# A change to a kernel

A Trainium2 kernel in raw Bass for eight cores. Each change is traced through the code before it is run; then its result is given, and at the end why.

## The inputs

The reference program's inputs, by name, type and shape, before any split over the cores:

~~~text
L0_attn_x: float32 [8, 2048, 1024]
L0_attn_fwd_a_logit: float32 [1024]
L0_attn_fwd_Wx: float32 [1024, 1024]
L0_attn_fwd_bx: float32 [1024]
L0_attn_fwd_Wgx: float32 [1024, 1024]
L0_attn_fwd_bgx: float32 [1024]
L0_attn_fwd_Wga: float32 [1024, 1024]
L0_attn_fwd_bga: float32 [1024]
L0_attn_fwd_Wo: float32 [1024, 1024]
L0_attn_fwd_bo: float32 [1024]
L0_attn_bwd_a_logit: float32 [1024]
L0_attn_bwd_Wx: float32 [1024, 1024]
L0_attn_bwd_bx: float32 [1024]
L0_attn_bwd_Wgx: float32 [1024, 1024]
L0_attn_bwd_bgx: float32 [1024]
L0_attn_bwd_Wga: float32 [1024, 1024]
L0_attn_bwd_bga: float32 [1024]
L0_attn_bwd_Wo: float32 [1024, 1024]
L0_attn_bwd_bo: float32 [1024]
L0_attn_ld_W: float32 [1024, 1024]
L0_attn_ld_b: float32 [1024]
L0_ffn_weights: float32 [1024, 1024]
L0_ffn_scale: float32 [1024]
L0_ffn_bias: float32 [1024]
~~~

## The kernel

This version passes the check below.

~~~python
import numpy as np
import concourse.bass as bass
import concourse.mybir as mybir
from concourse.bass_utils import run_bass_kernel_spmd
F32 = mybir.dt.float32
BF16 = mybir.dt.bfloat16
AF = mybir.ActivationFunctionType
ALU = mybir.AluOpType
D = 1024
S = 2048
B = 8
CH = 8
NT = 4
EPS = 1e-5
VEC_NAMES = ["af", "ab", "bxf", "bxb", "bgxf", "bgxb", "bgaf", "bgab",
             "bof", "bob"]
VCOL = {n: i * 8 for i, n in enumerate(VEC_NAMES)}
W_NAMES = ["Wxf", "Wxb", "Wgxf", "Wgxb", "Wgaf", "Wgab", "Wof", "Wob", "Wld", "Wffn"]
PLAN = [("L", t) for t in range(4)]
for q in range(1, 4):
    for g in range(4):
        PLAN += [("W", q, 2 * g), ("W", q, 2 * g + 1), ("F", 4 * q - 4 + g)]
    PLAN += [("L", 4 * q + t) for t in range(4)]
LAST = list(range(12, 16))
PLAN += [("F", t) for t in LAST]
FIN = {t: t - 4 for t in range(4, 16)}
def build_program():
    nc = bass.Bass("TRN2", target_bir_lowering=False)
    x_hbm = nc.dram_tensor("x", [128, 4 * 4096], F32, kind="ExternalInput")
    xt_hbm = nc.dram_tensor("xt", [S, D], F32, kind="ExternalInput")
    rows_hbm = nc.dram_tensor("rows", [3, D], F32, kind="ExternalInput")
    w_hbm = {}
    for wn in W_NAMES:
        w_hbm[wn] = nc.dram_tensor(wn, [128, CH * D], F32, kind="ExternalInput")
    vecs_hbm = nc.dram_tensor("vecs", [128, 8 * len(VEC_NAMES)], F32, kind="ExternalInput")
    out_hbm = nc.dram_tensor("out", [S, D], F32, kind="ExternalOutput")
    A1 = nc.alloc_sbuf_tensor("A1", [128, 16384], BF16)
    A2 = nc.alloc_sbuf_tensor("A2", [128, 16384], BF16)
    A3 = nc.alloc_sbuf_tensor("A3", [128, 16384], BF16)
    A4 = nc.alloc_sbuf_tensor("A4", [128, 16384], BF16)
    A5 = nc.alloc_sbuf_tensor("A5", [128, 16384], BF16)
    SL = nc.alloc_sbuf_tensor("SL", [128, 4096], BF16)
    WO = nc.alloc_sbuf_tensor("WO", [128, 16384], BF16)
    ldb_sb = nc.alloc_sbuf_tensor("ldb_sb", [128, 1024], F32)
    wt_sb = nc.alloc_sbuf_tensor("wt_sb", [128, 512], F32)
    stat_sb = nc.alloc_sbuf_tensor("stat_sb", [128, 2 * 16 * 5], F32)
    vecs_sb = nc.alloc_sbuf_tensor("vecs_sb", [128, 8 * len(VEC_NAMES)], F32)
    dvec_sb = nc.alloc_sbuf_tensor("dvec_sb", [128, 48], F32)
    ps = nc.alloc_psum_tensor("ps", [128, 4096], F32)
    def f32v(arena, byte_off, n):
        return arena.ap()[:, byte_off // 2: byte_off // 2 + 2 * n].bitcast(F32)
    def vcol(nm, o):
        return vecs_sb[:, VCOL[nm] + o: VCOL[nm] + o + 1]
    def bank(b, n=1):
        return ps.ap()[:, b * 512:(b + n) * 512]
    def wtile(base_ap, o, k):
        return base_ap[:, o * 1024 + k * 128: o * 1024 + (k + 1) * 128]
    def slab(wn, o):
        return w_hbm[wn].ap()[:, o * 1024:(o + 1) * 1024]
    def pair(ap2):
        return ap2.rearrange("p (c t) -> p c t", c=2)
    eps_ap = dvec_sb[:, 40:41]
    xp_ap = [f32v(A5, 4096 * i, 1024) for i in range(8)]
    xg3 = A1.ap().rearrange("p (k t) -> p k t", k=CH)
    gx_ap = [f32v(A4, 0, 2048), f32v(A5, 0, 2048)]
    ga_ap = [f32v(A4, 8192, 2048), f32v(A5, 8192, 2048)]
    ab_ap = [f32v(A4, 16384, 2048), f32v(A5, 16384, 2048)]
    slab_ap = [SL.ap()[:, i * 1024:(i + 1) * 1024] for i in range(4)]
    wof, wob = WO.ap()[:, 0:8192], WO.ap()[:, 8192:16384]
    wld = A3.ap()[:, 0:8192]
    def rowslab(base, k):
        return base[:, k * 1024:(k + 1) * 1024]
    def wsg(k):
        return (A4 if k < 4 else A5).ap()[:, 12288 + (k % 4) * 1024: 12288 + (k % 4 + 1) * 1024]
    def xf(i):
        return f32v(SL, (i % 2) * 4096, 1024) if i in (2, 3) else f32v(A4, (i % 2) * 4096, 1024)
    def g2(k):
        return A5.ap()[:, k * 512:(k + 1) * 512]
    def xr(t):
        return f32v(A4, 8192 + (t % 4) * 4096, 1024)
    def x1(t):
        base = A5.ap()[:, 4096:8192] if t < 12 else A2.ap()[:, 0:4096]
        return base[:, (t % 4) * 1024:(t % 4 + 1) * 1024]
    def x1t(q):
        base = A5.ap()[:, 8192:12288] if q < 3 else A2.ap()[:, 4096:8192]
        return base.rearrange("p (k t) -> p k t", k=CH)
    def ff(t):
        if t >= 12:
            return f32v(A1, (t - 12) * 4096, 1024)
        return f32v(SL, (t % 4) * 4096, 1024) if t % 4 < 2 else f32v(A3, 8192 + (t % 4) * 4096, 1024)
    fsc_row, fbi_row = f32v(A3, 24576, 1024), f32v(A3, 28672, 1024)
    def stat(norm, t, j):
        c = (norm * 16 + t) * 5 + j
        return stat_sb[:, c:c + 1]
    def tokens(hbm, t):
        return hbm.ap()[t * 128:(t + 1) * 128, :]
    TILES = [it for it in PLAN if it[0] != "W"]
    def tile_pair(it):
        return bank(4 + 2 * (TILES.index(it) % 2), 2)
    sem = nc.alloc_semaphore
    d_vecs = sem("d_vecs")
    d_xp = [sem(f"d_xp{i}") for i in range(8)]
    d_xp0b = sem("d_xp0b")
    d_wx = [sem(f"d_wx{i}") for i in range(16)]
    d_slab = [sem(f"d_slab{i}") for i in range(4)]
    d_wo = [sem(f"d_wo{i}") for i in range(16)]
    d_wld = [sem(f"d_wld{i}") for i in range(8)]
    d_wt = sem("d_wt")
    d_xf = [sem(f"d_xf{i}") for i in range(4)]
    d_xr = [sem(f"d_xr{i}") for i in range(4)]
    d_rows = [sem(f"d_rows{i}") for i in range(3)]
    d_x1t = [sem(f"d_x1t{i}") for i in range(4)]
    d_out = [sem(f"d_out{i}") for i in range(4)]
    d_last = [sem(f"d_last{i}") for i in range(len(LAST))]
    s_const = sem("s_const")
    s_ae = sem("s_ae")
    s_dvec = sem("s_dvec")
    s_warm = sem("s_warm")
    s_gelu = sem("s_gelu")
    s_p2 = sem("s_p2")
    s_xb = sem("s_xb")
    s_gx = sem("s_gx")
    s_ga = sem("s_ga")
    s_sig = sem("s_sig")
    s_a = sem("s_a")
    s_asq = sem("s_asq")
    s_t = sem("s_t")
    s_gxx = sem("s_gxx")
    s_xin = sem("s_xin")
    s_scan = sem("s_scan")
    s_sgn = sem("s_sgn")
    s_rows = sem("s_rows")
    s_wo = sem("s_wo")
    s_u = sem("s_u")
    s_g2 = sem("s_g2")
    s_xx = sem("s_xx")
    s_ld = sem("s_ld")
    s_r1 = sem("s_r1")
    s_sq1 = sem("s_sq1")
    s_m1 = sem("s_m1")
    s_var1 = sem("s_var1")
    s_ln1 = sem("s_ln1")
    s_rstd1 = sem("s_rstd1")
    s_x1 = sem("s_x1")
    s_ff = sem("s_ff")
    s_fs = sem("s_fs")
    s_fb = sem("s_fb")
    s_rl = sem("s_rl")
    s_r2 = sem("s_r2")
    s_sq2 = sem("s_sq2")
    s_m2 = sem("s_m2")
    s_var2 = sem("s_var2")
    s_ln2 = sem("s_ln2")
    s_rstd2 = sem("s_rstd2")
    s_nm2 = sem("s_nm2")
    s_o = sem("s_o")
    def store(e, t):
        e.wait_ge(s_o, t + 1)
        e.dma_start(tokens(out_hbm, t), ff(t)).then_inc(d_last[t - LAST[0]] if t in LAST else d_out[t % 4], 16)
    def load_xf(e, i):
        if i in (2, 3):
            e.wait_ge(s_gx, 16)
            e.wait_ge(s_ga, 16)
        if i >= 4:
            e.wait_ge(s_u, 2 * i - 6 if i < 6 else 2 * i - 2)
        e.dma_start(xf(i), x_hbm.ap()[:, i * 1024:(i + 1) * 1024]).then_inc(d_xf[i if i < 4 else i % 2], 16)
    def load_xr(e, t):
        e.dma_start(xr(t), tokens(xt_hbm, t)).then_inc(d_xr[t % 4], 16)
    def sync_program(e):
        x0 = x_hbm.ap()[:, 0:1024]
        e.dma_start(xp_ap[0][:, 0:512], x0[:, 0:512]).then_inc(d_xp[0], 16)
        e.dma_start(xp_ap[0][:, 512:1024], x0[:, 512:1024]).then_inc(d_xp0b, 16)
        for j in range(1, 16):
            if j == 4:
                e.wait_ge(d_wx[5], 16)
            if j >= 8:
                e.wait_ge(s_gelu, j - 6)
            e.dma_start(xp_ap[j % 8], x_hbm.ap()[:, j * 1024:(j + 1) * 1024]).then_inc(d_xp[j % 8], 16)
        e.dma_start(ldb_sb[:], row(0)).then_inc(d_rows[0], 16)
        for n in range(16):
            if n > 0:
                e.wait_ge(s_sgn, n)
            e.dma_start(wt_sb[:], w_hbm["Wffn"].ap()[:, n * 512:(n + 1) * 512]).then_inc(d_wt, 16)
        e.wait_ge(s_scan, 15)
        for i in range(4):
            load_xf(e, i)
        load_xr(e, 0)
        e.wait_ge(d_wld[4], 16)
        for t in range(1, 4):
            load_xr(e, t)
        load_xf(e, 4)
        load_xf(e, 5)
        e.wait_ge(s_gxx, 16)
        e.dma_start(fsc_row, row(1)).then_inc(d_rows[1], 16)
        e.dma_start(fbi_row, row(2)).then_inc(d_rows[2], 16)
        for t in range(16):
            e.wait_ge(s_x1, t + 1)
            if 4 <= t < 12:
                e.wait_ge(s_ff, t - 3)
            if t >= 12:
                e.wait_ge(s_wo, 32)
            e.dma_start_transpose(x1t(t // 4)[:, :, (t % 4) * 128:(t % 4 + 1) * 128], x1(t)
                                  ).then_inc(d_x1t[t % 4], 16)
            if t < 12:
                load_xr(e, t + 4)
            if t % 4 == 3:
                for i in range(t + 3, min(t + 7, 16)):
                    load_xf(e, i)
        for t in LAST:
            store(e, t)
        for i in range(len(LAST)):
            e.wait_ge(d_last[i], 16)
    def row(j):
        return bass.AP(rows_hbm, j * D, [[0, 128], [1, D]])
    def gpsimd_program(e):
        for k in range(CH):
            e.dma_start(A4.ap()[:, k * 1024:(k + 1) * 1024], slab("Wxf", k)).then_inc(d_wx[k], 16)
        e.wait_ge(d_xp[5], 32)
        for oc in range(CH):
            e.dma_start(A4.ap()[:, 8192 + oc * 1024: 8192 + (oc + 1) * 1024], slab("Wxb", oc)
                        ).then_inc(d_wx[8 + oc], 16)
        for n in range(16):
            o = n % CH
            names = ("Wgxf", "Wgaf") if n < 8 else ("Wgxb", "Wgab")
            if n >= 2:
                e.wait_ge(s_gx, n - 1)
            e.dma_start(slab_ap[n % 2], slab(names[0], o)).then_inc(d_slab[n % 2], 16)
            if n >= 2:
                e.wait_ge(s_ga, n - 1)
            e.dma_start(slab_ap[2 + n % 2], slab(names[1], o)).then_inc(d_slab[2 + n % 2], 16)
            e.dma_start(WO.ap()[:, n * 1024:(n + 1) * 1024], slab("Wof" if n < 8 else "Wob", o)
                        ).then_inc(d_wo[n], 16)
        e.wait_ge(s_ga, 16)
        e.wait_ge(s_gxx, 12)
        for k in range(CH):
            e.dma_start(rowslab(wld, k), slab("Wld", k)).then_inc(d_wld[k], 16)
        for t in range(LAST[0]):
            store(e, t)
        for i in range(4):
            e.wait_ge(d_out[i], 48)
    def tensor_program(e):
        def fwd(q, o, k):
            return e.matmul(bank(o), A4.ap()[:, k * 1024 + o * 128: k * 1024 + (o + 1) * 128],
                            A1.ap()[:, k * 2048 + q * 512: k * 2048 + (q + 1) * 512],
                            start=k == 0, stop=k == CH - 1)
        for k in range(6):
            e.wait_ge(s_gelu, [1, 2, 3, 3, 4, 4][k])
            e.wait_ge(d_wx[k], 16)
            for o in range(CH):
                fwd(0, o, k)
        e.wait_ge(s_gelu, 5)
        for o in range(CH):
            for k in range(6, CH):
                if o == 0:
                    e.wait_ge(d_wx[k], 16)
                mm = fwd(0, o, k)
            mm.then_inc(s_p2, 1)
        for k in range(6):
            if k % 2 == 0:
                e.wait_ge(s_gelu, 6 + k // 2)
            for o in range(4):
                if k == 0:
                    e.wait_ge(s_xb, o + 1)
                fwd(1, o, k)
        e.wait_ge(s_gelu, 9)
        for o in range(4):
            for k in range(6, CH):
                mm = fwd(1, o, k)
            mm.then_inc(s_p2, 1)
        for q in range(1, 4):
            for o in range(4 if q == 1 else 0, CH):
                e.wait_ge(s_xb, 8 * (q - 1) + o + 1)
                for k in range(CH):
                    if o == 0 and k % 2 == 0:
                        e.wait_ge(s_gelu, 4 * q + k // 2 + 2)
                    mm = fwd(q, o, k)
                mm.then_inc(s_p2, 1)
        for o in range(CH):
            e.wait_ge(d_wx[8 + o], 16)
            for q in range(4):
                u = 32 + 4 * o + q
                e.wait_ge(s_xb, u - 7)
                for k in range(CH):
                    mm = e.matmul(bank(u % 8), wtile(A4.ap()[:, 8192:16384], o, k),
                                  A1.ap()[:, k * 2048 + q * 512: k * 2048 + (q + 1) * 512],
                                  start=k == 0, stop=k == CH - 1)
                mm.then_inc(s_p2, 1)
        for n in range(16):
            xb = A2 if n < CH else A3
            for g in range(2):
                if n == 0:
                    e.wait_ge(s_xb, 60 + 4 * g)
                else:
                    e.wait_ge(s_sig, 2 * (n - 1) + g + 1)
                e.wait_ge(d_slab[2 * g + n % 2], 16 * (n // 2 + 1))
                for k in range(CH):
                    for t in range(NT):
                        mm = e.matmul(bank(4 * g + t), slab_ap[2 * g + n % 2][:, k * 128:(k + 1) * 128],
                                      xb.ap()[:, k * 2048 + t * 512: k * 2048 + (t + 1) * 512],
                                      start=k == 0, stop=k == CH - 1)
                mm.then_inc(s_ga if g else s_gx, 1)
        def hcol(arena, q, k):
            return arena.ap()[:, k * 2048 + q * 512: k * 2048 + (q + 1) * 512]
        e.wait_ge(s_scan, 8)
        for o in range(CH):
            e.wait_ge(s_sig, 31 + o // 4)
            e.wait_ge(d_wo[o], 16)
            for k in range(CH):
                e.matmul(bank(o), wtile(wof, o, k), hcol(A1, 0, k), start=k == 0, stop=False)
        for o in range(CH):
            e.wait_ge(d_wo[8 + o], 16)
            for k in range(CH):
                if o == 0:
                    e.wait_ge(s_scan, 8 + k + 1)
                mm = e.matmul(bank(o), wtile(wob, o, k), hcol(A2, 0, k), start=False, stop=k == CH - 1)
            mm.then_inc(s_wo, 1)
        def pair_free(it):
            i = TILES.index(it)
            if i < 2:
                e.wait_ge(s_g2, 6 + 2 * i)
            else:
                before = TILES[i - 2]
                e.wait_ge(s_r1 if before[0] == "L" else s_fs, before[1] + 1)
        def tile_matmuls(it, lhs, rhs, k):
            for h in range(2):
                mm = e.matmul(tile_pair(it)[:, h * 512:(h + 1) * 512], lhs, rhs[:, h * 512:(h + 1) * 512],
                              start=k == 0, stop=k == CH - 1)
            return mm
        for it in PLAN:
            if it[0] == "W":
                q, o = it[1], it[2]
                e.wait_ge(s_g2, 8 * q + o - 3 if o >= 4 else 8 * (q - 1) + o + 5)
                for k in range(CH):
                    e.matmul(bank(o % 4), wtile(wof, o, k), hcol(A1, q, k), start=k == 0, stop=False)
                for k in range(CH):
                    mm = e.matmul(bank(o % 4), wtile(wob, o, k), hcol(A2, q, k), start=False, stop=k == CH - 1)
                mm.then_inc(s_wo, 1)
            elif it[0] == "L":
                t = it[1]
                q, c = t // 4, (t % 4) * 128
                pair_free(it)
                for k in range(CH):
                    if c == 0:
                        e.wait_ge(s_g2, 8 * q + k + 1)
                    if t == 0:
                        e.wait_ge(d_wld[k], 16)
                    mm = tile_matmuls(it, g2(k)[:, c:c + 128], rowslab(wld, k), k)
                mm.then_inc(s_ld, 1)
            else:
                t = it[1]
                q, c = t // 4, (t % 4) * 128
                pair_free(it)
                e.wait_ge(d_x1t[t % 4], 16 * (q + 1))
                if t == 0:
                    e.wait_ge(s_sgn, 16)
                for k in range(CH):
                    mm = tile_matmuls(it, x1t(q)[:, k, c:c + 128], wsg(k), k)
                mm.then_inc(s_ff, 1)
    def scalar_program(e):
        e.dma_start(vecs_sb[:], vecs_hbm.ap()).then_inc(d_vecs, 16)
        e.wait_ge(s_const, 3)
        e.activation(dvec_sb[:, 43:44], dvec_sb[:, 42:43], AF.Gelu_apprx_tanh).then_inc(s_warm, 1)
        e.wait_ge(d_xp[0], 16)
        e.activation(xg3[:, 0, 0:512], xp_ap[0][:, 0:512], AF.Gelu_apprx_tanh).then_inc(s_gelu, 1)
        e.wait_ge(d_xp0b, 16)
        e.activation(xg3[:, 1, 0:512], xp_ap[0][:, 512:1024], AF.Gelu_apprx_tanh).then_inc(s_gelu, 1)
        for j in range(1, 16):
            q, c = j // 4, 2 * (j % 4)
            e.wait_ge(d_xp[j % 8], 16 * (j // 8 + 1))
            e.activation(xg3[:, c:c + 2, q * 512:(q + 1) * 512], pair(xp_ap[j % 8]), AF.Gelu_apprx_tanh
                         ).then_inc(s_gelu, 1)
        e.wait_ge(d_vecs, 16)
        e.activation(dvec_sb[:, 0:8], vecs_sb[:, VCOL["af"]:VCOL["af"] + 8], AF.Sigmoid).then_inc(s_ae, 1)
        e.activation(dvec_sb[:, 8:16], vecs_sb[:, VCOL["ab"]:VCOL["ab"] + 8], AF.Sigmoid).then_inc(s_ae, 1)
        for n in range(16):
            o, p = n % CH, n % 2
            e.wait_ge(s_gx, n + 1)
            if n >= 2:
                e.wait_ge(s_scan, n - 1)
            e.activation(gx_ap[p], bank(0, 4), AF.Sigmoid, bias=vcol("bgxf" if n < CH else "bgxb", o)
                         ).then_inc(s_sig, 1)
            e.wait_ge(s_ga, n + 1)
            e.activation(ga_ap[p], bank(4, 4), AF.Sigmoid, bias=vcol("bgaf" if n < CH else "bgab", o)
                         ).then_inc(s_sig, 1)
            e.wait_ge(s_a, n + 1)
            e.activation(ga_ap[p], ab_ap[p], AF.Square).then_inc(s_asq, 1)
            e.wait_ge(s_asq, n + 1)
            e.activation(ga_ap[p], ga_ap[p], AF.Sqrt, bias=1.0, scale=-1.0).then_inc(s_t, 1)
        def gelu_u(q, o):
            if q > 0 and o == 0:
                e.wait_ge(s_ld, 4 * q)
            e.wait_ge(s_u, 8 * q + o + 1)
            e.activation(g2(o), bank(o if q == 0 else o % 4), AF.Gelu_apprx_tanh, bias=dvec_sb[:, 16 + o:17 + o]
                         ).then_inc(s_g2, 1)
        def square1(t):
            e.wait_ge(s_r1, t + 1)
            if 4 <= t < 12:
                e.wait_ge(s_sq2, t - 3)
            if t >= 12:
                e.wait_ge(s_wo, 32)
            e.activation(x1(t), xr(t), AF.Square, scale=1.0 / 32, accum_out=stat(0, t, 1)).then_inc(s_sq1, 1)
        def rstd1(t):
            e.wait_ge(s_var1, t + 1)
            e.activation(stat(0, t, 4), stat(0, t, 3), AF.Ln, bias=eps_ap, scale=-1.0).then_inc(s_ln1, 1)
            e.wait_ge(s_ln1, t + 1)
            e.activation(stat(0, t, 4), stat(0, t, 4), AF.Exp, scale=-0.5).then_inc(s_rstd1, 1)
        def relu(t):
            e.wait_ge(s_fb, t + 1)
            e.activation(ff(t), ff(t), AF.Relu).then_inc(s_rl, 1)
        def square2(t):
            e.wait_ge(s_r2, t + 1)
            e.activation(x1(t), ff(t), AF.Square, bias=dvec_sb[:, 41:42], scale=1.0 / 32,
                         accum_out=stat(1, t, 1)).then_inc(s_sq2, 1)
        def rstd2(t):
            e.wait_ge(s_var2, t + 1)
            e.activation(stat(1, t, 4), stat(1, t, 3), AF.Ln, bias=eps_ap, scale=-1.0).then_inc(s_ln2, 1)
            e.wait_ge(s_ln2, t + 1)
            e.activation(stat(1, t, 4), stat(1, t, 4), AF.Exp, scale=-0.5).then_inc(s_rstd2, 1)
        def apply2(t):
            e.wait_ge(s_nm2, t + 1)
            e.activation(ff(t), ff(t), AF.Identity, bias=stat(1, t, 2), scale=stat(1, t, 4)).then_inc(s_o, 1)
        for o in range(CH):
            gelu_u(0, o)
        owed = None
        for it in PLAN:
            t = it[1]
            if it[0] == "W":
                gelu_u(it[1], it[2])
            elif it[0] == "L":
                square1(t)
            if owed is not None:
                square2(owed)
                owed = None
            if it[0] == "L":
                rstd1(t)
                if t in FIN:
                    rstd2(FIN[t])
                if t % 4 > 0 and t - 1 in FIN:
                    apply2(FIN[t - 1])
                if t % 4 == 3 and t in FIN:
                    apply2(FIN[t])
            if it[0] == "F":
                relu(t)
                owed = t
                if t - 1 in LAST:
                    rstd2(t - 1)
                if t - 2 in LAST:
                    apply2(t - 2)
        square2(LAST[-1])
        apply2(LAST[-2])
        rstd2(LAST[-1])
        apply2(LAST[-1])
    def vector_program(e):
        e.memset(eps_ap, EPS).then_inc(s_const, 1)
        e.memset(dvec_sb[:, 41:42], -100.0 / 32).then_inc(s_const, 1)
        e.memset(dvec_sb[:, 42:43], 0.0).then_inc(s_const, 1)
        e.wait_ge(d_vecs, 16)
        e.tensor_add(dvec_sb[:, 16:24], vecs_sb[:, VCOL["bof"]:VCOL["bof"] + 8],
                     vecs_sb[:, VCOL["bob"]:VCOL["bob"] + 8]).then_inc(s_dvec, 1)
        e.wait_ge(s_dvec, 1)
        e.tensor_scalar_mul(dvec_sb[:, 16:24], dvec_sb[:, 16:24], 0.5).then_inc(s_dvec, 1)
        e.wait_ge(s_dvec, 2)
        e.wait_ge(s_const, 3)
        for u in range(64):
            if u < 32:
                xb, q, o, bias = A2, u // 8, u % 8, "bxf"
            else:
                xb, q, o, bias = A3, u % 4, (u - 32) // 4, "bxb"
            e.wait_ge(s_p2, u + 1)
            e.tensor_scalar_add(xb.ap()[:, o * 2048 + q * 512: o * 2048 + (q + 1) * 512], bank(u % 8),
                                vcol(bias, o)).then_inc(s_xb, 1)
        e.wait_ge(s_xb, 64)
        e.wait_ge(s_ae, 2)
        for n in range(16):
            d, o, p = n // CH, n % CH, n % 2
            e.wait_ge(s_sig, 2 * n + 2)
            if n >= 2:
                e.wait_ge(s_scan, n - 1)
            e.tensor_single_scalar(ab_ap[p], ga_ap[p], dvec_sb[:, 8 * d + o: 8 * d + o + 1], ALU.mult
                                   ).then_inc(s_a, 1)
            e.tensor_mul(gx_ap[p], gx_ap[p], (A2 if d == 0 else A3).ap()[:, o * 2048:(o + 1) * 2048]
                         ).then_inc(s_gxx, 1)
            e.wait_ge(d_wt, 16 * (n + 1))
            e.tensor_scalar(wsg(n // 2)[:, (n % 2) * 512:(n % 2 + 1) * 512], wt_sb[:], 0.0, 0.5,
                            ALU.is_ge, ALU.subtract).then_inc(s_sgn, 1)
            e.wait_ge(s_gxx, n + 1)
            e.wait_ge(s_t, n + 1)
            e.tensor_mul(gx_ap[p], gx_ap[p], ga_ap[p]).then_inc(s_xin, 1)
            e.wait_ge(s_xin, n + 1)
            hv = (A1 if d == 0 else A2).ap()[:, o * 2048:(o + 1) * 2048]
            if d == 0:
                e.tensor_tensor_scan(hv, ab_ap[p], gx_ap[p], 0.0, ALU.mult, ALU.add).then_inc(s_scan, 1)
            else:
                e.tensor_tensor_scan(hv[:, ::-1], ab_ap[p][:, ::-1], gx_ap[p][:, ::-1], 0.0,
                                     ALU.mult, ALU.add).then_inc(s_scan, 1)
        def mix(q, o):
            i = 4 * q + o // 2
            e.wait_ge(s_wo, 8 * q + o + 1)
            e.wait_ge(d_xf[i if i < 4 else i % 2], 16 if i < 4 else 16 * (i // 2))
            b = bank(o if q == 0 else o % 4)
            e.scalar_tensor_tensor(b, b, 0.5, xf(i)[:, (o % 2) * 512:(o % 2 + 1) * 512], ALU.mult, ALU.add
                                   ).then_inc(s_u, 1)
        def residual(t):
            e.wait_ge(d_xr[t % 4], 16 * (t // 4 + 1))
            e.scalar_tensor_tensor(xr(t), xr(t), 2.0, ldb_sb[:], ALU.mult, ALU.add).then_inc(s_xx, 1)
        def res1(t):
            e.wait_ge(s_xx, t + 1)
            e.wait_ge(s_ld, t + 1)
            e.scalar_tensor_tensor(xr(t), tile_pair(("L", t)), 1.0, xr(t), ALU.mult, ALU.add,
                                   accum_out=stat(0, t, 0)).then_inc(s_r1, 1)
        def mean1(t):
            e.wait_ge(s_r1, t + 1)
            e.tensor_scalar_mul(stat(0, t, 2), stat(0, t, 0), 1.0 / D).then_inc(s_m1, 1)
        def var1(t):
            e.wait_ge(s_sq1, t + 1)
            e.wait_ge(s_m1, t + 1)
            e.scalar_tensor_tensor(stat(0, t, 3), stat(0, t, 2), stat(0, t, 2), stat(0, t, 1),
                                   ALU.mult, ALU.subtract).then_inc(s_var1, 1)
        def apply1(t):
            e.wait_ge(s_rstd1, t + 1)
            e.tensor_scalar(x1(t), xr(t), stat(0, t, 2), stat(0, t, 4), ALU.subtract, ALU.mult).then_inc(s_x1, 1)
        def scaled(t):
            e.wait_ge(s_ff, t + 1)
            if 4 <= t < 12:
                e.wait_ge(d_out[t % 4], 16 * (t // 4))
            e.tensor_tensor(ff(t), tile_pair(("F", t)), fsc_row, ALU.mult).then_inc(s_fs, 1)
        def biased(t):
            e.wait_ge(s_fs, t + 1)
            e.tensor_tensor(ff(t), ff(t), fbi_row, ALU.add).then_inc(s_fb, 1)
        def res2(t):
            e.wait_ge(s_rl, t + 1)
            e.scalar_tensor_tensor(ff(t), ff(t), 200.0, x1(t), ALU.min, ALU.add, accum_out=stat(1, t, 0)
                                   ).then_inc(s_r2, 1)
            e.wait_ge(s_r2, t + 1)
            e.tensor_scalar(stat(1, t, 2), stat(1, t, 0), 1.0 / D, -100.0, ALU.mult, ALU.add).then_inc(s_m2, 1)
        def var2(t):
            e.wait_ge(s_sq2, t + 1)
            e.wait_ge(s_m2, t + 1)
            e.scalar_tensor_tensor(stat(1, t, 3), stat(1, t, 2), stat(1, t, 2), stat(1, t, 1),
                                   ALU.mult, ALU.subtract).then_inc(s_var2, 1)
        def nmean2(t):
            e.wait_ge(s_rstd2, t + 1)
            e.scalar_tensor_tensor(stat(1, t, 2), stat(1, t, 0), -1.0 / D, stat(1, t, 4), ALU.mult, ALU.mult
                                   ).then_inc(s_nm2, 1)
        def rows_ready():
            e.wait_ge(d_rows[1], 16)
            e.tensor_scalar_mul(fsc_row, fsc_row, 2.0).then_inc(s_rows, 1)
            e.wait_ge(d_rows[2], 16)
            e.tensor_scalar_add(fbi_row, fbi_row, 100.0).then_inc(s_rows, 1)
            e.wait_ge(s_rows, 2)
        for o in range(CH):
            mix(0, o)
        e.wait_ge(d_rows[0], 16)
        residual(0)
        owed = None
        for it in PLAN:
            t = it[1]
            if it[0] == "W":
                q, o = it[1], it[2]
                mix(q, o)
                if owed is not None:
                    res2(owed)
                    owed = None
                if o % 2 == 1:
                    residual(4 * q + o // 2)
            elif it[0] == "L":
                res1(t)
                if t % 4 > 0:
                    apply1(t - 1)
                if owed is not None:
                    res2(owed)
                    owed = None
                if t in FIN:
                    var2(FIN[t])
                if t % 4 > 0 and t - 1 in FIN:
                    nmean2(FIN[t - 1])
                mean1(t)
                if t < 3:
                    residual(t + 1)
                var1(t)
                if t % 4 == 3:
                    apply1(t)
                    if t in FIN:
                        nmean2(FIN[t])
                if t == 3:
                    rows_ready()
            else:
                scaled(t)
                if owed is not None:
                    res2(owed)
                biased(t)
                if t - 1 in LAST:
                    var2(t - 1)
                if t - 2 in LAST:
                    nmean2(t - 2)
                owed = t
        res2(LAST[-1])
        nmean2(LAST[-2])
        var2(LAST[-1])
        nmean2(LAST[-1])
    with nc.Block() as block:
        @block.tensor
        def _(e):
            tensor_program(e)
        @block.vector
        def _(e):
            vector_program(e)
        @block.scalar
        def _(e):
            scalar_program(e)
        @block.sync
        def _(e):
            sync_program(e)
        @block.gpsimd
        def _(e):
            gpsimd_program(e)
    nc.finalize()
    return nc
_NC_CACHE = {}
def _blocked(w):
    return np.ascontiguousarray(
        w.reshape(8, 128, 8, 128).transpose(1, 2, 0, 3).reshape(128, 8192))
def _by_rows(w):
    return np.ascontiguousarray(w.reshape(8, 128, 1024).transpose(1, 0, 2).reshape(128, 8192))
def kernel(L0_attn_x, L0_attn_fwd_a_logit, L0_attn_fwd_Wx, L0_attn_fwd_bx,
           L0_attn_fwd_Wgx, L0_attn_fwd_bgx, L0_attn_fwd_Wga, L0_attn_fwd_bga,
           L0_attn_fwd_Wo, L0_attn_fwd_bo, L0_attn_bwd_a_logit, L0_attn_bwd_Wx,
           L0_attn_bwd_bx, L0_attn_bwd_Wgx, L0_attn_bwd_bgx, L0_attn_bwd_Wga,
           L0_attn_bwd_bga, L0_attn_bwd_Wo, L0_attn_bwd_bo, L0_attn_ld_W,
           L0_attn_ld_b, L0_ffn_weights, L0_ffn_scale, L0_ffn_bias):
    x = np.asarray(L0_attn_x, dtype=np.float32)
    assert x.shape == (B, S, D)
    if "nc" not in _NC_CACHE:
        _NC_CACHE["nc"] = build_program()
    nc = _NC_CACHE["nc"]
    wmap = {
        "Wxf": _by_rows(np.asarray(L0_attn_fwd_Wx, np.float32)),
        "Wxb": _blocked(np.asarray(L0_attn_bwd_Wx, np.float32)),
        "Wgxf": _blocked(np.asarray(L0_attn_fwd_Wgx, np.float32)),
        "Wgxb": _blocked(np.asarray(L0_attn_bwd_Wgx, np.float32)),
        "Wgaf": _blocked(np.asarray(L0_attn_fwd_Wga, np.float32)),
        "Wgab": _blocked(np.asarray(L0_attn_bwd_Wga, np.float32)),
        "Wof": _blocked(np.asarray(L0_attn_fwd_Wo, np.float32)),
        "Wob": _blocked(np.asarray(L0_attn_bwd_Wo, np.float32)),
        "Wld": _by_rows(np.asarray(L0_attn_ld_W, np.float32)),
        "Wffn": _by_rows(np.ascontiguousarray(np.asarray(L0_ffn_weights, np.float32).T)),
    }
    vecs = np.zeros((128, 8 * len(VEC_NAMES)), np.float32)
    rows = np.stack([np.asarray(v, np.float32) for v in (L0_attn_ld_b, L0_ffn_scale, L0_ffn_bias)])
    vv = {
        "af": L0_attn_fwd_a_logit, "ab": L0_attn_bwd_a_logit,
        "bxf": L0_attn_fwd_bx, "bxb": L0_attn_bwd_bx,
        "bgxf": L0_attn_fwd_bgx, "bgxb": L0_attn_bwd_bgx,
        "bgaf": L0_attn_fwd_bga, "bgab": L0_attn_bwd_bga,
        "bof": L0_attn_fwd_bo, "bob": L0_attn_bwd_bo,
    }
    for nm, v in vv.items():
        vecs[:, VCOL[nm]:VCOL[nm] + 8] = np.asarray(v, np.float32).reshape(8, 128).T
    in_maps = []
    for b in range(B):
        m = {"x": np.ascontiguousarray(x[b].reshape(4, 512, 8, 128).transpose(3, 0, 2, 1).reshape(128, 16384)),
             "xt": x[b], "rows": rows, "vecs": vecs}
        m.update(wmap)
        in_maps.append(m)
    res = run_bass_kernel_spmd(nc, in_maps, core_ids=list(range(B)))
    out = np.empty((B, S, D), np.float32)
    for b in range(B):
        out[b] = np.asarray(res.results[b]["out"]).reshape(S, D)
    return out
~~~

## The check

Each version is built for the chip and then run in the instruction-level simulator with its race detector on. The run must end, and the outputs must be finite and agree with the reference within bounds. A version can fail by a data race, a semaphore race, a deadlock, NaN or inf, wrong values, a read of memory that it has not written, or a refusal by the build. The simulator fills memory that was never written with NaN and refuses most reads of bytes that still belong to an earlier tile.

## Change 1, to the kernel above

~~~diff
--- before.py
+++ after.py
@@ -33,6 +33,7 @@
     for wn in W_NAMES:
         w_hbm[wn] = nc.dram_tensor(wn, [128, CH * D], F32, kind="ExternalInput")
     vecs_hbm = nc.dram_tensor("vecs", [128, 8 * len(VEC_NAMES)], F32, kind="ExternalInput")
+    x1s_hbm = nc.dram_tensor("x1s", [4, 128, D], BF16, kind="Internal")
     out_hbm = nc.dram_tensor("out", [S, D], F32, kind="ExternalOutput")
     A1 = nc.alloc_sbuf_tensor("A1", [128, 16384], BF16)
     A2 = nc.alloc_sbuf_tensor("A2", [128, 16384], BF16)
@@ -81,9 +82,11 @@
     def x1(t):
         base = A5.ap()[:, 4096:8192] if t < 12 else A2.ap()[:, 0:4096]
         return base[:, (t % 4) * 1024:(t % 4 + 1) * 1024]
-    def x1t(q):
-        base = A5.ap()[:, 8192:12288] if q < 3 else A2.ap()[:, 4096:8192]
-        return base.rearrange("p (k t) -> p k t", k=CH)
+    def x1t(t):
+        base = A5.ap()[:, 8192:12288] if t < 12 else A2.ap()[:, 4096:8192]
+        return base[:, (t % 4) * 1024:(t % 4 + 1) * 1024].rearrange("p (a k j) -> p a k j", a=4, k=CH)
+    def x1b(t):
+        return A4.ap()[:, 4096 + (t % 4) * 2048: 4096 + (t % 4) * 2048 + 1024]
     def ff(t):
         if t >= 12:
             return f32v(A1, (t - 12) * 4096, 1024)
@@ -109,6 +112,7 @@
     d_xf = [sem(f"d_xf{i}") for i in range(4)]
     d_xr = [sem(f"d_xr{i}") for i in range(4)]
     d_rows = [sem(f"d_rows{i}") for i in range(3)]
+    d_x1s = [sem(f"d_x1s{i}") for i in range(4)]
     d_x1t = [sem(f"d_x1t{i}") for i in range(4)]
     d_out = [sem(f"d_out{i}") for i in range(4)]
     d_last = [sem(f"d_last{i}") for i in range(len(LAST))]
@@ -142,6 +146,7 @@
     s_ln1 = sem("s_ln1")
     s_rstd1 = sem("s_rstd1")
     s_x1 = sem("s_x1")
+    s_x1b = sem("s_x1b")
     s_ff = sem("s_ff")
     s_fs = sem("s_fs")
     s_fb = sem("s_fb")
@@ -194,15 +199,16 @@
         e.dma_start(fsc_row, row(1)).then_inc(d_rows[1], 16)
         e.dma_start(fbi_row, row(2)).then_inc(d_rows[2], 16)
         for t in range(16):
-            e.wait_ge(s_x1, t + 1)
-            if 4 <= t < 12:
-                e.wait_ge(s_ff, t - 3)
-            if t >= 12:
-                e.wait_ge(s_wo, 32)
-            e.dma_start_transpose(x1t(t // 4)[:, :, (t % 4) * 128:(t % 4 + 1) * 128], x1(t)
-                                  ).then_inc(d_x1t[t % 4], 16)
-            if t < 12:
-                load_xr(e, t + 4)
+            if t >= 4:
+                e.wait_ge(d_x1t[t % 4], 16 * (t // 4))
+            e.wait_ge(s_x1b, t + 1)
+            for a in range(4):
+                e.dma_start(bass.AP(x1s_hbm, (t % 4) * 128 * D + a * 256, [[D, 32], [32 * D, 4], [1, 256]]),
+                            x1b(t)[32 * a:32 * a + 32, :].rearrange("p (b n) -> p b n", b=4)
+                            ).then_inc(d_x1s[t % 4], 16)
+            if 1 <= t < 13:
+                e.wait_ge(d_x1s[(t - 1) % 4], 64 * ((t - 1) // 4 + 1))
+                load_xr(e, t + 3)
             if t % 4 == 3:
                 for i in range(t + 3, min(t + 7, 16)):
                     load_xf(e, i)
@@ -234,8 +240,15 @@
         e.wait_ge(s_gxx, 12)
         for k in range(CH):
             e.dma_start(rowslab(wld, k), slab("Wld", k)).then_inc(d_wld[k], 16)
-        for t in range(LAST[0]):
-            store(e, t)
+        for t in range(16):
+            e.wait_ge(d_x1s[t % 4], 64 * (t // 4 + 1))
+            if 4 <= t < 12:
+                e.wait_ge(s_ff, t - 3)
+            if t >= 12:
+                e.wait_ge(s_wo, 32)
+            e.dma_start(x1t(t), x1s_hbm.ap()[t % 4, :, :]).then_inc(d_x1t[t % 4], 16)
+            if t >= 4:
+                store(e, t - 4)
         for i in range(4):
             e.wait_ge(d_out[i], 48)
     def tensor_program(e):
@@ -354,7 +367,7 @@
                 if t == 0:
                     e.wait_ge(s_sgn, 16)
                 for k in range(CH):
-                    mm = tile_matmuls(it, x1t(q)[:, k, c:c + 128], wsg(k), k)
+                    mm = tile_matmuls(it, x1t(t)[:, :, k, :], wsg(k), k)
                 mm.then_inc(s_ff, 1)
     def scalar_program(e):
         e.dma_start(vecs_sb[:], vecs_hbm.ap()).then_inc(d_vecs, 16)
@@ -519,6 +532,10 @@
         def apply1(t):
             e.wait_ge(s_rstd1, t + 1)
             e.tensor_scalar(x1(t), xr(t), stat(0, t, 2), stat(0, t, 4), ALU.subtract, ALU.mult).then_inc(s_x1, 1)
+        def turned(t):
+            e.wait_ge(s_x1, t + 1)
+            e.transpose(x1b(t).rearrange("p (b k j) -> p b k j", b=4, k=CH),
+                        x1(t).rearrange("p (k b i) -> p b k i", b=4, k=CH)).then_inc(s_x1b, 1)
         def scaled(t):
             e.wait_ge(s_ff, t + 1)
             if 4 <= t < 12:
@@ -567,6 +584,7 @@
                 res1(t)
                 if t % 4 > 0:
                     apply1(t - 1)
+                    turned(t - 1)
                 if owed is not None:
                     res2(owed)
                     owed = None
@@ -580,6 +598,7 @@
                 var1(t)
                 if t % 4 == 3:
                     apply1(t)
+                    turned(t)
                     if t in FIN:
                         nmean2(FIN[t])
                 if t == 3:
~~~

### Trace

1. The diff, hunk by hunk.
 - `x1s_hbm`: new Internal DRAM scratch, 4 slots of [128, 1024] bf16.
 - `x1t` is now per tile: slot `t % 4` of 1024 columns in A5 8192:12288, or A2 4096:8192 for t >= 12, viewed p, a, k, j. `x1b(t)` is new: A4 columns 4096 + (t%4)*2048, 1024 wide.
 - New semaphores `d_x1s[4]` and `s_x1b`.
 - Sync loop: the DMA transpose goes; four scatters per tile into `x1s` come in. `load_xr(e, t + 4)` under `t < 12` becomes `load_xr(e, t + 3)` under `1 <= t < 13`.
 - Gpsimd: loop of 16 loads of `x1t` from scratch, with `store(e, t - 4)` behind each from t = 4 on.
 - Tensor: F reads `x1t(t)[:, :, k, :]`.
 - Vector: `turned(t)`, called after each `apply1`.

2. Data path of the new transpose. `turned` writes x1b[32a+i, b*256+k*32+j] from x1[32a+j, k*128+b*32+i], since the Trainium skill gives VectorE's transpose as independent 32×32 blocks. The scatter for `a` puts partition 32a+i, block b, at scratch row 32b+i, column a*256+k*32+j. The load then has partition 32b+i = feature within chunk k, and (a, j) = token 32a+j. `x1t(t)[:, :, k, :]` is therefore [128, 4, 32] = 128 tokens in order against `wsg(k)`. All 128×1024 elements are covered, because a = 0..3 fills columns 0, 256, 512 and 768. Values agree.

3. Does x1b overwrite live bytes? `xr(t)` starts at byte 8192 + (t%4)*4096, column 4096 + (t%4)*2048, with 2048 columns, so x1b(t) is the first half of xr(t). Last readers of xr(t): `square1(t)`, which precedes `rstd1(t)` through `s_sq1` and `s_var1`, and `apply1(t)`, closed by `e.wait_ge(s_x1, t + 1)` in `turned`. The first scatter waits on `s_x1b >= t + 1`, so written bytes are read. The next writer, `load_xr(t+4)`, follows `d_x1s[t%4] >= 64*(t//4+1)`: four DMAs of 16 make 64, so it waits for all of them. No overlap remains.

4. Can `d_x1s` be met by a mixture of tiles? Slot 0: t = 0 raises it to 64 and t = 4 to 128. The scatters of t = 4 come after `d_x1t[0] >= 16`, and gpsimd increments that only after its own wait for 64. The sync engine passed 64 at t = 1. Increments of different tiles in a slot are not in flight together. Scratch slot reuse is ordered by the same `d_x1t` wait, as the load that reads the slot has finished.

5. x1t reuse and x1 reuse. Gpsimd load t = 4 waits `s_ff >= 1`, i.e. F0's matmuls, the readers of slot 0; t = 11 waits `s_ff >= 8`. Tiles 12 to 15 go to A2 after `s_wo >= 32`, the last reads of hcol(A2). x1(t) is read by `turned(t)` on VectorE before `res2(t)`, and `square2(t)` waits `s_r2`, so the overwrite follows. These places hold.

6. Legality of the new operands. The transpose is bf16 in and out, SBUF to SBUF, both dims multiples of 32. The scatters' SBUF side steps partitions in dim 0 only and splits the row into 4×256, within the row. Both new DMA legs are plain copies, on SP and Pool. The stationary operand is a 128-element stepped view. The Trainium skill does not say whether the builder takes a 4-D view for the block transpose; nothing printed refuses it.

7. The moved load: does every `load_xr` still come before its reader needs it? Sync iterations run as follows.
 - t = 0: waits `s_x1b >= 1`; no load.
 - t = 1: waits `s_x1b >= 2`, then `d_x1s[0] >= 64`, loads xr(4).
 - t = 2: loads xr(5).
 - t = 3: `s_x1b >= 4`, loads xr(6); then `load_xf` for i = 6..9, with `s_u` at least 10, 12, 14, 16.
 - t = 4: first `d_x1t[0] >= 16`, then `e.wait_ge(s_x1b, t + 1)` = 5, the scatters, `d_x1s[3] >= 64`, and only then xr(7).
 So the fourth load of each group sits behind `turned` of the next group's first tile. Formerly xr(7) was issued at t = 3, before any wait on tile 4.

8. Who gives `s_x1b` its fifth count? `turned(4)`, called at item ("L", 5) under `t % 4 > 0`. VectorE's earlier items for q = 1 are W(1,0), W(1,1), F0, ..., W(1,6), W(1,7), F3, then L4, L5. At W(1,7) the code does `mix(1, 7)` and, as o is odd, `residual(4 * q + o // 2)` = residual(7). That waits `d_xr[3] >= 16 * (7 // 4 + 1)` = 32. `load_xr(3)` gave 16; the other 16 come from `load_xr(7)` alone.

9. Is the cycle closed on every schedule? VectorE at residual(7) needs `d_xr[3]` = 32; sync issues that load after `s_x1b >= 5`; VectorE issues turned(4) after residual(7). Both are fixed program orders on in-order instruction streams. No other engine calls `load_xr` or increments `s_x1b`. `mix(1, 7)` itself passes: it needs xf(7) on `d_xf[1] >= 48`, loaded when `s_u >= 12`; `load_xf` for i = 9 then gets `s_u >= 16` from it, so sync does reach t = 4 and stops there with `s_x1b` at 4.

10. Does anything earlier stop the run? L0 to L3 use xr(0) to xr(3), loaded before the loop; turned(0..3) feed the first four scratch trips; F0 to F2 need `d_x1t[0..2]` at 16, which gpsimd gives without a wait on `s_ff`. VectorE gets through F2 and `mix(1, 7)`. Gpsimd at t = 4 stands on `d_x1s[0] >= 128`, which sync has not issued. Tensor finishes F3's matmuls, then stands at L4 on PSUM release that VectorE cannot give.

11. Weighing. The address arithmetic and reuse waits hold; the doubtful legality of the 4-D transpose view is only possible. The wait cycle between `residual(7)` on VectorE and `load_xr(7)` on sync is certain and comes in the first pipelined group. The forecast is that the run stops with VectorE on `d_xr[3]` and sync on `s_x1b`.

Verdict before the run: it deadlocks (chance of passing: 3 in 100).

### Result

The version was refused by the build.

~~~text
AssertionError: matmul: the stationary operand (lhsT) lowers to [[16384, 128], [256, 4], [1, 32]], which must be a [K, M] pattern with exactly one free dimension (got 3 dims including the partition dim); slice or rearrange lhsT so its free dims merge (the compiler back end: "RHS AP can only have one free dimension")
  line 621, in build_program: @block.tensor
  line 623, in _: tensor_program(e)
  line 370, in tensor_program: mm = tile_matmuls(it, x1t(t)[:, :, k, :], wsg(k), k)
  line 339, in tile_matmuls: mm = e.matmul(tile_pair(it)[:, h * 512:(h + 1) * 512], lhs, rhs[:, h * 512:(h + 1) * 512],
~~~

## Trying a fix

The message refuses the stationary operand `x1t(t)[:, :, k, :]`: its three dimensions are 128 partitions at step 16384, 4 blocks `a` at step 256 and 32 tokens `j` at step 1. Since 32 steps of 1 do not reach 256, the free pair cannot merge. The change's layout `(a k j)` set this off. One repair is to give token 32a+j one constant step. Writing each transposed block with `j` at step 8 and `k` at step 1 puts it at (32a+j)*8+k; the scatters keep their 256-element runs, whereas reordering in a DMA would cut them to 32. The load can then use a flat destination. The build stopped before the wait cycle of steps 7 to 9 could show; `load_xr(7)` must precede the wait for `s_x1b` 5.

~~~diff
--- before.py
+++ after.py
@@ -85,5 +85,5 @@
     def x1t(t):
         base = A5.ap()[:, 8192:12288] if t < 12 else A2.ap()[:, 4096:8192]
-        return base[:, (t % 4) * 1024:(t % 4 + 1) * 1024].rearrange("p (a k j) -> p a k j", a=4, k=CH)
+        return base[:, (t % 4) * 1024:(t % 4 + 1) * 1024]
     def x1b(t):
         return A4.ap()[:, 4096 + (t % 4) * 2048: 4096 + (t % 4) * 2048 + 1024]
@@ -207,7 +207,7 @@
                             x1b(t)[32 * a:32 * a + 32, :].rearrange("p (b n) -> p b n", b=4)
                             ).then_inc(d_x1s[t % 4], 16)
-            if 1 <= t < 13:
-                e.wait_ge(d_x1s[(t - 1) % 4], 64 * ((t - 1) // 4 + 1))
-                load_xr(e, t + 3)
+            if t < 12:
+                e.wait_ge(d_x1s[t % 4], 64 * (t // 4 + 1))
+                load_xr(e, t + 4)
             if t % 4 == 3:
                 for i in range(t + 3, min(t + 7, 16)):
@@ -368,5 +368,5 @@
                     e.wait_ge(s_sgn, 16)
                 for k in range(CH):
-                    mm = tile_matmuls(it, x1t(t)[:, :, k, :], wsg(k), k)
+                    mm = tile_matmuls(it, x1t(t).rearrange("p (m k) -> p m k", k=CH)[:, :, k], wsg(k), k)
                 mm.then_inc(s_ff, 1)
     def scalar_program(e):
@@ -535,5 +535,5 @@
         def turned(t):
             e.wait_ge(s_x1, t + 1)
-            e.transpose(x1b(t).rearrange("p (b k j) -> p b k j", b=4, k=CH),
+            e.transpose(x1b(t).rearrange("p (b j k) -> p b k j", b=4, k=CH),
                         x1(t).rearrange("p (k b i) -> p b k i", b=4, k=CH)).then_inc(s_x1b, 1)
         def scaled(t):
~~~

Each stationary slice becomes 128 elements at step 8, one free dimension, with the tokens in order. `load_xr(7)` now waits only for the four scatters of tile 3, so `residual(7)` can run and `turned(4)` can follow. The main risk is the block transpose, built after the tensor program: it may refuse three free dimensions or an output step of 8. The waits on the scratch and on `d_x1s` still hold, so passing is more likely than not. Chance of passing: 66 in 100.

The patched version passed the check.

The pass confirms that the build takes the step-8 stationary slice and the block transpose with three free dimensions, and that the run ends with right values; the patched version was not run on a chip. The patch cures both faults. It gives up one overlap: for tiles 0 to 11 sync now waits for the tile's own scatters before it issues the next tile's, where only every fourth load (`load_xr` of 7, 11 and 15) needed moving. No hunk ran alone, and no run showed the wait cycle.

## Why change 1 failed

The deciding rule is the builder's own, stated in its message: after lowering, lhsT has exactly one free dimension. Before the change `x1t(q)[:, k, c:c + 128]` was one run of step 1.

The second fault, found by steps 7 to 9, rests on another rule: a load may not stand behind a count that its own reader's engine gives only after reading. Before the change `load_xr(e, t + 4)` at t = 3 came ahead of every wait on tile 4.

On a chip. The build refuses this version, so no program exists and nothing reaches a chip.

The trace in hindsight. Step 6 went wrong: "The stationary operand is a 128-element stepped view." It counted elements and never formed the steps, though step 2 had the layout in hand. Its doubt fell on the 4-D transpose view instead, and the patched version, which still has 4-D views there, was accepted.

Steps 7 to 9 name a second fault that is real by the printed code, but the build stopped first, so their forecast of a deadlock was not what the check gave.

Step 10 is wrong about TensorE. For its PSUM release L4 needs only `s_fs` = 3, given by `scaled(2)`. The stop would be at L5, on `scaled(3)`.

To carry over. When a change re-lays the buffer that feeds a matmul's stationary operand, write out the [step, count] pairs after slicing and check that the free dims merge into one. A count of 128 elements does not show it.
